# A change to a kernel

A Trainium2 kernel in raw Bass. Each change is traced through the code before it is run; then its result is given, and at the end why.

## The inputs

From the reference program:

~~~python
kernel_name = 'mk_prb_d2_jaxref_r8_0fd839'
~~~

The reference program's inputs, by name, type and shape:

~~~text
L0_attn_x: float32 [8, 512, 128]
L0_attn_W_qkv: float32 [128, 384]
L0_attn_W_proj: float32 [128, 128]
L0_attn_b_proj: float32 [128]
L0_attn_lambda_q1: float32 [4]
L0_attn_lambda_k1: float32 [4]
L0_attn_lambda_q2: float32 [4]
L0_attn_lambda_k2: float32 [4]
L0_attn_subln_w: float32 [8]
L0_ffn_weight: float32 [128, 128]
L0_ffn_bias: float32 [128]
L1_attn_w_qkv: float32 [128, 384]
L1_attn_w_proj: float32 [128, 128]
L1_ffn_k0: bool [256, 512]
L1_ffn_k1: bool [512, 512]
L1_ffn_k2: bool [512, 128]
L1_ffn_s0: float32 []
L1_ffn_s1: float32 []
L1_ffn_s2: float32 []
~~~

## The kernel

This version passes the check below. Parts that the changes do not touch are left out, as marked.

~~~python
from contextlib import ExitStack
import numpy as np
import concourse.bass as bass
from concourse import mybir
ALU = mybir.AluOpType
ACT = mybir.ActivationFunctionType
AX = mybir.AxisListType
F32 = mybir.dt.float32
F32R = mybir.dt.float32r
BF16 = mybir.dt.bfloat16
I32 = mybir.dt.int32
U8 = mybir.dt.uint8
P = 128
NSEQ, N, D = 8, 512, 128
T = N // P
H, HD = 16, 8
STEPS = 16
PARTS = 2
DQK = (4, 8)
MAPS = (2, 1)
ROWS = tuple(PARTS * PARTS * d for d in DQK)
TILES = (4, 2)
TILE_ROWS = (32, 64)
HEADS = (2 * H, H)
SCALE = (4 ** -0.5, 8 ** -0.5)
BOUND = (60.0, 84.0)
NORM_LIMIT = tuple(b * b * (1 - 2.0 ** -6) for b in BOUND)
VW = HD + 1
VHEAD = 2 * VW
VROW = (H - 1) * VHEAD + 32 + 2
FF = 512
NF = FF // P
BLOCK = 32
FP6_MAX = 7.5
SCALE_EPS = 1e-30
EPS = 1e-5
FLT_MAX = float(np.finfo(np.float32).max)
SQUARE_CLAMP = 2e19
LAMBDA_INIT = 0.8 - 0.6 * float(np.exp(-0.3 * 12))
RSQRT_SEED = float(0x5F3759DF)
NEWTON = 3
RSQRT_OPS = 2 + 3 * NEWTON
RSQRT_HALF = 2 + 3
WARM = 60
ORDER = ([("A", 0), ("B", 0), ("A", 1), ("B", 1), ("C", 0)] + [(kind, b - (kind == "C")) for b in range(2, 6) for kind in "ABC"]
         + [("A", 6), ("B", 6), ("A", 7), ("B", 7), ("C", 5), ("C", 6), ("C", 7)])
UNITS = len(ORDER)
INDEX = {unit: u for u, unit in enumerate(ORDER)}
TAKER = dict(x_t0="dve", x_t1="dve", q0="dve", k0="dve", v0="dve", q1="dve", k1="dve", v1="dve",
             qk_norm1="dve", w_t="dve", quant_t="dve", quant_mm="dve",
             project0="dve", project1="dve", ff0="act", ff1="act", ff1_b="act", ff2="act", ff2_b="act", ff_t="dve",
             fast="dve")
PE_ONLY = ("ff1", "ff2")
PROLOGUE = [*(("norm0", 0, part) for part in range(5)), ("fast_cols", 0), ("x_t0", 0), ("bound0", 0),
            ("fast", 0, "q", 0), ("fast", 0, "q", 1), ("fast", 0, "k", 0), ("q0", 0), ("k0", 0), ("exact0", 0)]
FAST = (("q", 0), ("q", 1), ("k", 0), ("k", 1))
IN_BRANCH = (*(("fast", 0, *f) for f in FAST[:3]), ("q0", 0), ("k0", 0))
OWN_BANK = {("fast", 0, "q", 0): 4, ("fast", 0, "q", 1): 2, ("fast", 0, "k", 0): 5, ("q0", 0): None}
FIRST = [
    {0: [("v0", 0)], 1: [("fast", 0, "k", 1)], 3: [("setup", 0)], 5: [("quant", 0, 0), ("quant", 0, 1)],
     6: [("quant", 0, 2), ("quant", 0, 3), ("quant", 0, 4)], 7: [("quant", 0, 5), ("quant", 0, 6), ("quant_t", 0), ("quant_w", 0)],
     9: [("take", 0, "A", 0), ("norm0", 1, 0)], 10: [("norm0", 1, 1)], 11: [("w_t", 0), ("regroup", 0, "A", 0)],
     12: [("bias", 0), ("quant_mm", 0)], 14: [("norm0", 1, 2), ("norm0", 1, 3)], 15: [("norm0", 1, 4), ("x_t0", 1)]},
    {0: [("q0", 1)], 1: [("take", 0, "A", 1)], 2: [("k0", 1), ("lambda", 0), ("regroup", 0, "A", 1)], 3: [("quant", 1, 0)],
     4: [("v0", 1), ("quant", 1, 1), ("quant", 1, 2)], 6: [("quant", 1, 3)], 7: [("quant", 1, 4)],
     9: [("exact0", 1), ("quant", 1, 5), ("take", 0, "B", 0), ("quant", 1, 6)], 10: [("regroup", 0, "B", 0)], 11: [("quant_t", 1)],
     12: [("bias", 1)], 13: [("quant_mm", 1)]},
    {1: [("take", 0, "B", 1), ("regroup", 0, "B", 1), ("combine", 0, 0)], 3: [("combine", 0, 1), ("combine", 0, 2)],
     4: [("combine", 0, 3)], 5: [("combine", 0, 4), ("combine", 0, 5)], 6: [("out_t0", 0), ("project0", 0), ("norm1", 0, 0)],
     8: [("norm1", 0, 1)], 9: [("take", 1, "A", 0), ("norm1", 0, 2), ("norm1", 0, 3)], 11: [("norm1", 0, 4), ("regroup", 1, "A", 0)],
     12: [("x_t1", 0)], 13: [("q1", 0)], 14: [("rope", 0, "q", 0), ("ff0", 0, 0)], 15: [("rope", 0, "q", 1), ("k1", 0)]},
    {0: [("take", 1, "A", 1), ("rope", 0, "k", 0)], 2: [("rope", 0, "k", 1), ("ff0", 0, 1)],
     3: [("qk_norm1", 0), ("norm0", 2, 0), ("norm0", 2, 1)], 4: [("v1", 0)], 5: [("exact1", 0)],
     6: [("ff0", 0, 2), ("norm0", 2, 2), ("ff0", 0, 3)], 7: [("norm0", 2, 3)], 8: [("norm0", 2, 4), ("x_t0", 2)],
     9: [("regroup", 1, "A", 1), ("take", 1, "B", 0), ("q0", 2)], 10: [("regroup", 1, "B", 0)], 11: [("k0", 2)],
     13: [("ff1", 0, 0), ("quant", 2, 0), ("quant", 2, 1), ("quant", 2, 2), ("quant", 2, 3), ("ff1_b", 0, 0)],
     14: [("ff1", 0, 1), ("quant", 2, 4)], 15: [("ff1_b", 0, 1), ("quant", 2, 5), ("quant", 2, 6)]},
    {1: [("ff1", 0, 2), ("take", 1, "B", 1), ("ff1_b", 0, 2)], 2: [("regroup", 1, "B", 1)],
     3: [("quant_t", 2), ("bias", 2), ("combine", 1, 0), ("combine", 1, 1), ("combine", 1, 2)], 4: [("quant_mm", 2)],
     5: [("combine", 1, 3)], 6: [("ff1", 0, 3), ("combine", 1, 4), ("ff1_b", 0, 3)], 7: [("exact0", 2), ("combine", 1, 5)],
     8: [("v0", 2)], 9: [("take", 0, "C", 0), ("out_t0", 1)], 10: [("regroup", 0, "C", 0), ("project0", 1), ("norm1", 1, 0)],
     11: [("norm1", 1, 1), ("norm1", 1, 2), ("norm1", 1, 3)], 12: [("norm1", 1, 4), ("ff2", 0), ("ff2_b", 0)], 14: [("x_t1", 1)],
     15: [("ff_t", 0)]},
]
LOOP = [
# ... lines 86 to 88 left out
     11: [("regroup", 0, "A", 0), ("project1", -2)], 12: [("exact1", -1)], 13: [("ff1", -1, 0), ("ff1_b", -1, 0), ("norm0", 1, 0)],
     14: [("ff1", -1, 1), ("norm0", 1, 1)], 15: [("ff1_b", -1, 1), ("norm0", 1, 2)]},
    {0: [("ff1", -1, 2), ("norm0", 1, 3)], 1: [("take", 0, "A", 1), ("norm0", 1, 4), ("ff1_b", -1, 2)],
     2: [("regroup", 0, "A", 1), ("x_t0", 1)], 3: [("quant", 1, 0)], 4: [("quant", 1, 1), ("q0", 1)],
     5: [("quant", 1, 2), ("quant", 1, 3)], 6: [("ff1", -1, 3), ("quant", 1, 4)], 7: [("ff1_b", -1, 3)], 8: [("k0", 1)],
     9: [("take", 0, "B", 0), ("quant", 1, 5)], 10: [("quant", 1, 6)], 11: [("regroup", 0, "B", 0), ("quant_t", 1)],
     12: [("bias", 1), ("quant_mm", 1)], 14: [("exact0", 1), ("ff2", -1)], 15: [("ff2_b", -1)]},
    {1: [("take", 0, "B", 1), ("ff_t", -1)], 2: [("regroup", 0, "B", 1)], 3: [("combine", 0, 0)], 4: [("v0", 1), ("combine", 0, 1)],
     5: [("combine", 0, 2), ("combine", 0, 3)], 7: [("combine", 0, 4), ("combine", 0, 5)], 8: [("out_t0", 0)],
     9: [("take", -1, "C", 0), ("regroup", -1, "C", 0), ("project0", 0), ("norm1", 0, 0)], 11: [("norm1", 0, 1), ("norm1", 0, 2)],
     13: [("norm1", 0, 3), ("norm1", 0, 4)], 14: [("x_t1", 0)]},
]
LAST = [
    {0: [("ff0", 5, 0)], 1: [("take", 4, "C", 1), ("ff0", 5, 1)], 2: [("regroup", 4, "C", 1), ("q1", 5), ("rope", 5, "q", 0)],
     3: [("out_t1", 4)], 4: [("ff0", 5, 2), ("rope", 5, "q", 1)], 5: [("k1", 5)], 7: [("rope", 5, "k", 0)],
     8: [("rope", 5, "k", 1), ("take", 6, "A", 0)], 9: [("ff0", 5, 3)], 10: [("v1", 5), ("regroup", 6, "A", 0)],
     11: [("qk_norm1", 5)], 12: [("project1", 4)], 13: [("exact1", 5), ("ff1", 5, 0), ("ff1_b", 5, 0), ("norm0", 7, 0)],
     14: [("norm0", 7, 1), ("ff1", 5, 1)], 15: [("ff1_b", 5, 1), ("norm0", 7, 2)]},
    {0: [("ff1", 5, 2), ("norm0", 7, 3)], 1: [("take", 6, "A", 1), ("norm0", 7, 4), ("ff1_b", 5, 2)],
     2: [("regroup", 6, "A", 1), ("quant", 7, 0), ("x_t0", 7)], 3: [("quant", 7, 1)],
     4: [("q0", 7), ("quant", 7, 2), ("quant", 7, 3), ("quant", 7, 4), ("quant", 7, 5)], 6: [("ff1", 5, 3)], 7: [("ff1_b", 5, 3)],
     8: [("k0", 7), ("bias", 7)], 10: [("quant", 7, 6)], 11: [("take", 6, "B", 0), ("regroup", 6, "B", 0), ("v0", 7)],
     12: [("exact0", 7), ("quant_t", 7)], 14: [("ff2", 5)]},
    {0: [("ff2_b", 5)], 1: [("take", 6, "B", 1)], 2: [("regroup", 6, "B", 1), ("v_move", 5), ("combine", 6, 0)],
     3: [("combine", 6, 1), ("combine", 6, 2), ("ff_t", 5)], 4: [("combine", 6, 3), ("quant_mm", 7)],
     5: [("combine", 6, 4), ("combine", 6, 5)], 6: [("out_t0", 6)], 7: [("project0", 6), ("norm1", 6, 0)], 9: [("take", 7, "A", 0)],
     10: [("norm1", 6, 1), ("norm1", 6, 2), ("norm1", 6, 3)], 11: [("norm1", 6, 4)], 12: [("regroup", 7, "A", 0), ("x_t1", 6)],
     13: [("q1", 6)], 14: [("rope", 6, "q", 0), ("rope", 6, "q", 1), ("ff0", 6, 0)], 15: [("k1", 6)]},
    {0: [("take", 7, "A", 1), ("regroup", 7, "A", 1)], 1: [("v1", 6)], 2: [("rope", 6, "k", 0), ("ff0", 6, 1)],
     4: [("rope", 6, "k", 1), ("qk_norm1", 6)], 5: [("ff0", 6, 2)], 6: [("exact1", 6), ("ff0", 6, 3)], 8: [("ff1", 6, 0)],
     9: [("take", 7, "B", 0), ("ff1_b", 6, 0)], 10: [("regroup", 7, "B", 0), ("ff1", 6, 1)], 12: [("ff1_b", 6, 1)],
     13: [("ff1", 6, 2)], 14: [("ff1_b", 6, 2)], 15: [("ff1", 6, 3), ("ff1_b", 6, 3)]},
    {1: [("take", 7, "B", 1), ("regroup", 7, "B", 1)], 2: [("v_move", 6), ("combine", 7, 0), ("combine", 7, 1)],
     3: [("ff2", 6), ("ff2_b", 6), ("combine", 7, 2), ("combine", 7, 3)], 4: [("combine", 7, 4), ("combine", 7, 5), ("ff_t", 6)],
     5: [("out_t0", 7)], 6: [("project0", 7), ("norm1", 7, 0)], 7: [("norm1", 7, 1)], 8: [("norm1", 7, 2)], 9: [("take", 5, "C", 0)],
     10: [("norm1", 7, 3), ("norm1", 7, 4), ("regroup", 5, "C", 0)], 11: [("x_t1", 7)], 12: [("q1", 7)],
     13: [("rope", 7, "q", 0), ("rope", 7, "q", 1)], 14: [("k1", 7), ("rope", 7, "k", 0)], 15: [("ff0", 7, 0)]},
    {1: [("take", 5, "C", 1), ("v1", 7)], 2: [("rope", 7, "k", 1), ("regroup", 5, "C", 1)], 3: [("qk_norm1", 7)], 4: [("out_t1", 5)],
     5: [("project1", 5)], 6: [("ff0", 7, 1)], 7: [("ff0", 7, 2)], 8: [("exact1", 7), ("take", 6, "C", 0)], 9: [("ff0", 7, 3)],
# ... lines 128 to 132 left out
EPILOGUE = [("take", 7, "C", 1), ("regroup", 7, "C", 1), ("out_t1", 7), ("project1", 7)]
def of_body(table, b):
    return {s: [(name, b + off, *args) for name, off, *args in items] for s, items in table.items()}
TABLE = [*FIRST, *(of_body(table, b) for b in range(2, 6) for table in LOOP), *LAST]
def is_job(item):
    return item[0] in TAKER and item[0] not in PE_ONLY
class Plan:
    def __init__(self):
        self.made, self.taken, self.before = {}, {}, {}
        n, last = dict(dve=0, act=0), None
        for item in [*PROLOGUE, *(item for table in TABLE for s in range(STEPS) for item in table.get(s, [])), *EPILOGUE]:
# ... lines 144 to 152 left out
PLAN = Plan()
class Unit:
    def __init__(self, u):
        self.u = u
        self.kind, self.b = ORDER[u]
        self.layer = 1 if self.kind == "C" else 0
        self.first_step = STEPS * u
        self.v = (0 if self.b in (0, 7) else 1) if self.layer == 0 else 1 if self.b in (5, 7) else 0
        self.stack = "D" if (self.kind, self.b) == ("C", 6) else self.kind
        self.times = 0 if self.stack == "D" else self.b - (self.stack == "C" and self.b == 7)
    def pairs(self, s):
        return [(2 * (self.first_step + s) + half) % 3 for half in range(2)]
    def slot(self, s):
        return (self.first_step + s) % 3
def values_free(layer, b):
    U = Unit(INDEX["C" if layer else "A", b])
    earlier = [u for u in range(U.u) if Unit(u).v == U.v]
    return STEPS * (earlier[-1] + 1) if earlier else 0
def rows(ap, n):
    return ap.unsqueeze(len(ap.shape)).broadcast_to(list(ap.shape) + [n])
def two_layers(nc, x_in, w_qkv0, w_proj0, b_proj0, lq1, lk1, lq2, lk2, subln, w_ffn0, b_ffn0,
               w_qkv1, w_proj1, k0, k1, k2, s0, s1, s2, rope, out):
    with ExitStack() as ctx:
        def sb(name, shape, dt):
            return ctx.enter_context(nc.sbuf_tensor(name, shape, dt))
        def sem(name):
            return ctx.enter_context(nc.semaphore(name))
        ps_s = ctx.enter_context(nc.psum_tensor("ps_s", [P, 6, N], F32))
        ps_pv = ctx.enter_context(nc.psum_tensor("ps_pv", [P, N], F32))
        ps_misc = ctx.enter_context(nc.psum_tensor("ps_misc", [P, N], F32))
# ... lines 183 to 191 left out
        xn = sb("xn", [P, T, D], F32)
        xn_t = sb("xn_t", [P, N], F32)
# ... lines 194 to 196 left out
        quant = sb("quant", [P, N], F32)
# ... lines 198 to 202 left out
        h1_hi = sb("h1_hi", [P, NF, N], F32R)
        h1_lo = sb("h1_lo", [P, NF, N], F32R)
        xn_hi, xn_lo = h1_hi[:, NF - 1, :], h1_lo[:, NF - 1, :]
        ident = sb("ident", [P, P], F32)
# ... lines 207 to 224 left out
        bias = sb("bias", [P, 2, D], F32)
# ... lines 226 to 243 left out
        parts_dram = nc.dram_tensor("parts_dram", [16, 2, 4 * P, N], F32, kind="Internal").ap()
# ... lines 245 to 262 left out
        norm_ops = [sem("norm_ops0"), sem("norm_ops1")]
# ... lines 264 to 268 left out
        bound0_ops = sem("bound0_ops")
        first_written = [sem("first_written_q"), sem("first_written_k")]
        parts_written = [[sem(f"parts_written{layer}_{i}") for i in "qk"] for layer in range(2)]
        xn_split = sem("xn_split")
        ff_split = sem("ff_split")
        v_moved = sem("v_moved")
        first_half = sem("first_half")
# ... lines 276 to 297 left out
        LN_OPS = 7 + RSQRT_OPS
        SPLIT_OPS = 2
        ROPE_OPS = 3
        QUANT_OPS = 13
        QUANT_AT = (0, 3, 4, 6, 8, 10, 12, 13)
        COMBINE_OPS = 7 + RSQRT_OPS
        SHIFT_OPS = 2
        BOUND_OPS, BOUND0_OPS = 8, 5
        GEN_USES = tuple(n * T + 1 for n in HEADS)
        W_DMAS, FF_DMAS = 20, 5
        SETUP_OPS = 23
        FAST_OPS = 6
        K_ONES = 16 * 6
        FIRST_WRITTEN = 16 * PARTS
        LOADED = (16 * 2 * TILES[0], 16 * 2 * TILES[1])
        HALF_LOADED = 16 * 3 * TILES[1]
        SHIFTED, HALF_SHIFTED = 16 * PARTS, 16 * PARTS * TILES[1]
        def loaded(U, times):
            return LOADED[U.layer] * (times + 1) - (16 * TILES[0] if U.stack == "A" else 0)
        TAKEN = dict(dve=job_taken, act=job_taken_act)
        def wait(eng, s, value):
            if value > 0:
                eng.wait_ge(s, value)
        def wait_taken(eng, item):
            e, n = PLAN.taken[item]
            eng.wait_ge(TAKEN[e], n)
        def own_instruction(eng):
            eng.sem_inc(waits_passed, 1)
        def operands(U):
            if U.stack == "C":
                return q_c, k_c, 0, 8
            return q_ab, k_ab, (4 if U.stack == "B" else 0), (8 if U.stack == "D" else 4)
        def flag_of(layer, b):
            p = 1 + b if layer == 1 else 0
            return flags[0:1, p:p + 1]
        def bank_of(item):
            if item in OWN_BANK:
                return ps_pv[:] if OWN_BANK[item] is None else ps_s[:, OWN_BANK[item], :]
            return ps_misc[:]
        def write(eng, layer, b, i, maps, written):
            eng.wait_ge(split_ops[layer], (2 * b + i + 1) * SPLIT_OPS)
            own_instruction(eng)
            n = P // MAPS[layer]
            for m in maps:
                r = slice(n * m, n * (m + 1))
                for a in range(PARTS):
                    parts = qk_parts[r, 0, a].unsqueeze(1).broadcast_to([n, PARTS, N]) if i == 0 else qk_parts[r, 1]
                    dst = parts_of(layer, b, i)[m, PARTS * a:PARTS * (a + 1)].rearrange("a p n -> p a n")
                    eng.dma_start(dst, parts.bitcast(F32)).then_inc(written, 16)
        def all_written(layer, i, times):
            return 16 * PARTS * (MAPS[layer] * times - (layer == 0))
        def parts_of(layer, b, i):
            return parts_dram[b + 8 * layer, i].rearrange("(s a p) n -> s a p n", s=MAPS[layer], a=PARTS * PARTS)
        def group(U, half):
            return U.stack if half is None else "DE"[half]
        def load(eng, U, i, half=None):
            layer, d = U.layer, DQK[U.layer]
            dst = operands(U)[i]
            slot, n = operands(U)[2:]
            if U.u == 0:
                eng.wait_ge(first_written[i], FIRST_WRITTEN)
            else:
                eng.wait_ge(parts_written[layer][i], all_written(layer, i, U.b + 1))
            own_instruction(eng)
            src = parts_of(layer, U.b, i)[1 if U.kind == "B" else 0].rearrange("a (d l g) n -> g (a d) l n", d=d, g=TILES[layer])
            first, n = (0, n) if half is None else (n // 2 * half, n // 2)
            if U.u == 0:
                first, n = 2, 2
            for g in range(TILES[layer]):
                r = TILE_ROWS[layer] * g
                eng.dma_start(dst[r:r + ROWS[layer], slot + first:slot + first + n].bitcast(F32),
                              src[g, :, first:first + n]).then_inc(first_k_loaded if (U.u, i) == (0, 1) else qk_loaded[group(U, half)], 16)
        def load_shift(eng, U, half=None):
            layer = U.layer
            q = operands(U)[0]
            slot, n = operands(U)[2:]
            eng.wait_ge(shift_ops[layer], SHIFT_OPS * (U.b + 1))
            own_instruction(eng)
            h0 = H if U.kind == "B" else 0
# ... lines 377 to 382 left out
                    r, h = TILE_ROWS[layer] * g + ROWS[layer] + i, n * g + n // 2 * half
                    eng.dma_start(q[r:r + 1, n // 2 * half:n // 2 * (half + 1)].bitcast(F32),
                                  shift[h:h + n // 2, i, :].bitcast(F32)).then_inc(shift_loaded[group(U, half)], 16)
        def unit(kind, b):
            return Unit(INDEX[kind, b])
        def own_values(place):
            return v_aug[:, place, :, 0:H * VHEAD].rearrange("p t (h e) -> p t h e", h=H)[:, :, :, VW:VW + HD]
        block = ctx.enter_context(nc.Block())
        @block.sync
        def _(sp):
# ... lines 393 to 396 left out
            def load_qk(U):
                load(sp, U, 0)
                load(sp, U, 1)
            def scores_done(U):
                sp.wait_ge(scores_made, 2 * U.first_step)
            def writes(layer, b):
                for i in range(2):
                    write(sp, layer, b, i, range(MAPS[layer]), parts_written[layer][i])
            def load_weights():
                sp.dma_start(w1_raw, w_qkv1[:, 0:2 * D]).then_inc(w_loaded, 16)
                sp.dma_start(w1_v[:], w_qkv1[:, 2 * D:3 * D]).then_inc(w_loaded, 16)
                sp.dma_start(wf_raw, w_ffn0).then_inc(w_loaded, 16)
                sp.dma_start(bias[:, 0, :], b_proj0.partition_broadcast(P)).then_inc(w_loaded, 16)
                sp.dma_start(bias[:, 1, :], b_ffn0.partition_broadcast(P)).then_inc(w_loaded, 16)
                for i, v in enumerate((lq1, lk1, lq2, lk2)):
                    sp.dma_start(lam_in[:, i, :], v.partition_broadcast(P)).then_inc(w_loaded, 16)
                for w, w_proj in ((wp0, w_proj0), (wp1, w_proj1)):
                    by_row = w_proj.rearrange("(a j e) d -> j a e d", j=4, e=HD)
                    for j in range(4):
                        sp.dma_start(w[32 * j:32 * j + 32, :], by_row[j]).then_inc(w_loaded, 16)
            def load_factors():
                for i, v in enumerate((s0, s1, s2)):
                    sp.dma_start(s_bc[:, i:i + 1], v.partition_broadcast(P)).then_inc(w_loaded, 16)
# ... lines 420 to 470 left out
            for half in range(2):
                scores_done(unit("B", 7) if half == 0 else unit("C", 5))
                U = unit("C", 6)
# ... lines 474 to 485 left out
        def _(pool):
            nc.gpsimd.memset(ident[:], 0.0).then_inc(pool_made, 1)
            pool.wait_ge(pool_made, 1)
            nc.gpsimd.affine_select(out=ident[:], in_=ident[:], compare_op=ALU.not_equal, fill=1.0, base=0,
                                    pattern=[[-1, P]], channel_multiplier=1).then_inc(pool_made, 1)
# ... lines 491 to 493 left out
            nc.gpsimd.memset(v_aug[:], 0.0).then_inc(pool_made, 1)
            pool.wait_ge(pool_made, 5)
            for h in range(2):
                own = v_aug[:, h, :, 0:H * VHEAD].rearrange("p t (h e) -> p t h e", h=H)
                nc.gpsimd.memset(own[:, :, :, VHEAD - 1:VHEAD], 1.0).then_inc(v_ones_made, 1)
            pool.wait_ge(w0_made, 4)
            nc.gpsimd.tensor_tensor(quant[:, 0:2 * D], w0_qk[:].rearrange("p i d -> p (i d)"), w0_qk[:].rearrange("p i d -> p (i d)"),
                                    ALU.mult).then_inc(w0_squared, 1)
            pool.dma_start(k0_u8, k0.rearrange("(a p) f -> p a f", p=P)).then_inc(ff_loaded, 16)
            pool.dma_start(k1_u8, k1.rearrange("(a p) f -> p a f", p=P)).then_inc(ff_loaded, 16)
            pool.dma_start(k2_u8, k2.rearrange("(a p) f -> p a f", p=P)).then_inc(ff_loaded, 16)
            pool.dma_start(trig[:], rope.rearrange("c p n -> p c n")).then_inc(ff_loaded, 16)
            pool.dma_start(sub_col[:], subln).then_inc(ff_loaded, 16)
            x_dram = x_in.rearrange("b (p t) d -> b p (t d)", t=T)
            for b in range(1, NSEQ):
                pool.dma_start(x_all[:, b], x_dram[b].rearrange("p (t d) -> p t d", t=T)).then_inc(x_loaded, 16)
            write(pool, 0, 0, 1, [0], first_written[1])
            load(pool, unit("A", 0), 1)
            def split_xn(b):
                wait_taken(pool, ("x_t1", b))
                own_instruction(pool)
                nc.gpsimd.tensor_copy(xn_hi, xn_t[:]).then_inc(xn_split, 1)
                pool.wait_ge(xn_split, 2 * b + 1)
                nc.gpsimd.tensor_tensor(xn_lo, xn_t[:], xn_hi.bitcast(F32), ALU.subtract).then_inc(xn_split, 1)
            def store(b):
                wait_taken(pool, ("project1", b))
                own_instruction(pool)
                pool.dma_start(out[b].rearrange("(p t) d -> p t d", t=T), x_all[:, b]).then_inc(stored, 16)
            def move_values(b):
                wait_taken(pool, ("v1", b))
                pool.wait_ge(pv_made, values_free(1, b))
                nc.gpsimd.tensor_copy(own_values(unit("C", b).v), x_all[:, b - 5].rearrange("p t (h e) -> p t h e", h=H)).then_inc(v_moved, 1)
            def run(items):
                for name, b, *_ in items:
                    if name == "v_move":
                        move_values(b)
                    elif name == "x_t1":
                        split_xn(b)
                    elif name == "project1":
                        store(b)
# ... lines 534 to 536 left out
            run(EPILOGUE)
            pool.wait_ge(stored, 16 * NSEQ)
        @block.scalar
        def _(act):
            def job(item):
                if not is_job(item) or PLAN.taken[item][0] != "act":
                    return
                name, b = item[:2]
                act.wait_ge(job_made, PLAN.made[item])
                if name in ("ff0", "ff1_b"):
                    wait(act, ff_split, 2 * (2 * NF * b + (0 if name == "ff0" else NF) + item[2]))
                    nc.scalar.activation(ff_out[:], ps_misc[:], ACT.Relu).then_inc(job_taken_act, 1)
                elif name == "ff2_b":
                    nc.scalar.mul(ff_out[:], ps_misc[:], small[:, 14:15]).then_inc(job_taken_act, 1)
# ... lines 551 to 558 left out
            def fast_weights(n):
                i, slot = "qk".index(FAST[n][0]), FAST[n][1]
                dst = fast_w[:, n * P:(n + 1) * P].rearrange("p (g r) -> p g r", g=TILES[0])[:, :, 0:ROWS[0]].rearrange("p g (a d) -> p g a d", d=DQK[0])
                src = w0_raw[:, i * D + slot * H:i * D + (slot + 1) * H].rearrange("p (g d) -> p g d", g=TILES[0])
                nc.scalar.copy(dst, src.unsqueeze(2).broadcast_to([P, TILES[0], PARTS * PARTS, DQK[0]])).then_inc(fast_w_made, 1)
            for n in range(3):
                fast_weights(n)
            for i in range(2):
                for m in range(2):
                    src = w0_raw[:, i * D:(i + 1) * D].rearrange("p (s l g d) -> p s d l g", s=2, l=4, g=4)
                    dst = w0_qk[:, i, :].rearrange("p (s d l g) -> p s d l g", d=4, s=2, g=4)
                    nc.scalar.copy(dst[:, m], src[:, m]).then_inc(w0_made, 1)
            fast_weights(3)
            act.wait_ge(job_made, PLAN.made["x_t0", 0])
# ... lines 573 to 582 left out
            for u in range(UNITS):
                U = Unit(u)
                for s in range(STEPS):
                    S = U.first_step + s
# ... lines 587 to 600 left out
        def _(pe):
            def transposes(dst, src):
                for t in range(T):
                    ins = nc.tensor.transpose(dst[:, t * P:(t + 1) * P], src(t), ident[:])
                return ins
            def in_columns(ps, w, x):
                for j in range(4):
                    c = slice(32 * j, 32 * j + 32)
                    ins = nc.tensor.matmul(ps[c, :], w[:, c], x, start=True, stop=True)
                return ins
            def products(ps, w, hi, lo, start, stop):
                nc.tensor.matmul(ps, w, hi, start=start, stop=False)
                return nc.tensor.matmul(ps, w, lo, start=False, stop=stop)
            def job(item):
                name, b, *args = item
                ps = bank_of(item)
                def after(*earlier):
                    wait_taken(pe, earlier)
                if PLAN.before[item] is not None:
# ... lines 620 to 623 left out
                    pe.wait_ge(setup_ops, SETUP_OPS - 2)
                    pe.wait_ge(quant_ops, 2 * QUANT_OPS)
                    ins = nc.tensor.transpose(ps[:, 0:P], quant[:, 0:P], ident[:])
                elif name in ("x_t0", "x_t1"):
                    pe.wait_ge(norm_ops[layer], (b + 1) * LN_OPS)
                    if item == ("x_t0", 0):
                        for t in range(T):
                            ins = nc.tensor.transpose((ps if t < T // 2 else ps_s[:, 1, :])[:, t * P:(t + 1) * P], xn[:, t, :], ident[:])
                    else:
                        ins = transposes(ps, lambda t: xn[:, t, :])
                elif name == "fast":
                    after("x_t0", b)
                    pe.wait_ge(first_half, 1)
                    n = FAST.index(tuple(args))
                    pe.wait_ge(fast_w_made, n + 1)
                    ins = in_columns(ps, fast_w[:, n * P:(n + 1) * P], xn_t[:])
                elif name in ("q0", "k0", "q1", "k1"):
                    after("x_t" + name[1], b)
                    if item == ("q0", 0):
                        pe.wait_ge(w0_made, 4)
                    w = (w0_qk if layer == 0 else w1_qk)[:, 0 if name[0] == "q" else 1, :]
                    ins = in_columns(ps, w, xn_t[:])
                elif name in ("v0", "v1"):
                    after("x_t" + name[1], b)
                    w = (w0_v if layer == 0 else w1_v)[:]
                    for t in range(T):
                        ins = in_columns(ps[:, t * P:(t + 1) * P], xn_t[:, t * P:(t + 1) * P], w)
# ... lines 651 to 684 left out
            def heads_within(layer, b):
                if layer == 0:
                    pe.wait_ge(bound0_ops, BOUND0_OPS)
                else:
                    pe.wait_ge(bound_ops, BOUND_OPS * (b + 1))
                own_instruction(pe)
                return pe.value_load(flag_of(layer, b))
# ... lines 692 to 714 left out
            def scores(U, s):
                S = U.first_step + s
# ... lines 717 to 729 left out
            def pv(U, s):
                S = U.first_step + s
# ... lines 732 to 745 left out
            def run(items, holds=None):
                for item in items:
                    if item[0] in TAKER:
                        job(item)
                    elif item[0] in ("exact0", "exact1"):
                        exact_max(int(item[0][-1]), item[1], holds)
                    elif item[0] == "bound0":
                        pe.wait_ge(ones_made, 1)
                        pe.wait_ge(w0_squared, 1)
                        nc.tensor.matmul(ps_s[0:32, 3, 0:2 * D], ff_out[:, 0:32], quant[:, 0:2 * D], start=True, stop=True).then_inc(w0_summed, 1)
            def warm(n):
                for _ in range(n):
                    nc.tensor.transpose(ps_s[:, 0, 0:P], ident[:], ident[:])
# ... lines 759 to 762 left out
            for u in range(UNITS):
                U = Unit(u)
# ... lines 765 to 794 left out
        def _(dve):
            last = []
            def settled():
                if last:
                    dve.wait_ge(*last)
# ... lines 800 to 853 left out
                def step(ins):
                    ins.then_inc(quant_ops, 1)
                    done[0] += 1
                    last[:] = quant_ops, base + done[0]
                    dve.wait_ge(*last)
# ... lines 859 to 910 left out
            def square(b, i):
                hi = qk_parts[:, i, 0, :].bitcast(F32)
                nc.vector.tensor_tensor(qk_sq[:, i, :], hi, hi, ALU.mult).then_inc(bound_ops, 1)
                last[:] = bound_ops, BOUND_OPS * b + i + 1
            finished = [0]
            preps = [[1, 1], [0, 0]]
            def parts_free(layer, i):
                for other in range(2):
                    if preps[other][i]:
                        dve.wait_ge(parts_written[other][i], all_written(other, i, preps[other][i]))
                    if other == 0 and preps[0][i] == 1:
                        dve.wait_ge(first_written[i], FIRST_WRITTEN)
                preps[layer][i] += 1
# ... lines 924 to 940 left out
            def split_ff(name, b, f):
                hi, lo = ((h0_hi, h0_lo) if name == "ff0" else (h1_hi, h1_lo))
                hi, lo = hi[:, f, :], lo[:, f, :]
                n = 2 * (2 * NF * b + (0 if name == "ff0" else NF) + f)
                wait_taken(dve, (name, b, f))
                settled()
                nc.vector.tensor_copy(hi, ff_out[:]).then_inc(ff_split, 1)
                dve.wait_ge(ff_split, n + 1)
                nc.vector.tensor_tensor(lo, ff_out[:], hi.bitcast(F32), ALU.subtract).then_inc(ff_split, 1)
                last[:] = ff_split, n + 2
            def job(item):
# ... lines 952 to 964 left out
                settled()
                def taken(ins):
                    ins.then_inc(job_taken, 1)
                    last[:] = job_taken, n
                if name == "w_t":
                    taken(nc.vector.tensor_copy(wf_t[:], ps[:, 0:P]))
                elif item == ("x_t0", 0):
                    taken(nc.vector.tensor_copy(xn_t[:, 0:N // 2], ps[:, 0:N // 2]))
                elif name in ("x_t0", "x_t1"):
                    taken(nc.vector.tensor_copy(xn_t[:], ps))
                elif name == "quant_t":
                    taken(nc.vector.tensor_copy(quant_t[:], ps))
                elif name == "fast":
# ... lines 978 to 1004 left out
                    taken(nc.vector.tensor_copy(own_values(unit("C" if layer else "A", b).v), ps.rearrange("p (t h e) -> p t h e", t=T, h=H)))
# ... lines 1006 to 1029 left out
            def fast_operand(n):
                i, slot = "qk".index(FAST[n][0]), FAST[n][1]
                dve.wait_ge(fast_rounded, n + 1)
                return nc.vector.scalar_tensor_tensor((q_ab, k_ab)[i][:, slot, :], bank_of(("fast", 0, *FAST[n])), fast_low[:, i:i + 1],
                                                      fast_hi[:, n, :].bitcast(F32), ALU.mult, ALU.add)
            def first_parts():
                for n in range(3):
                    fast_operand(n).then_inc(job_taken, 1)
                for i, name in enumerate(("q0", "k0")):
                    ps, (hi, lo) = bank_of((name, 0)), (qk_parts[:, i, a, :] for a in range(PARTS))
                    dve.wait_ge(job_made, PLAN.made[name, 0])
                    dve.wait_ge(first_hi, i + 1)
                    nc.vector.tensor_tensor(lo, ps, hi.bitcast(F32), ALU.subtract).then_inc(split_ops[0], SPLIT_OPS)
                    dve.wait_ge(split_ops[0], (i + 1) * SPLIT_OPS)
                    dve.sem_inc(job_taken, 1)
            def fast_columns():
                settled()
                nc.vector.tensor_reduce(fast[:, 0:32], ident[:].rearrange("p (g r) -> p r g", g=TILES[0]), AX.X, ALU.add).then_inc(fast_ops, 1)
                dve.wait_ge(fast_ops, 1)
                nc.vector.tensor_reduce(fast_low[:, 0:1], fast[:, 8:16], AX.X, ALU.add).then_inc(fast_ops, 1)
                nc.vector.tensor_reduce(fast_low[:, 1:2], fast[:, 4:12], AX.X, ALU.add).then_inc(fast_ops, 1)
                nc.vector.memset(fast_ones[:, 0:1], 0.0).then_inc(fast_ops, 1)
                nc.vector.tensor_reduce(fast_ones[:, 1:2], fast[:, 16:18], AX.X, ALU.add).then_inc(fast_ops, 1)
                dve.wait_ge(fast_ops, 5)
                nc.vector.tensor_scalar(fast_sign, fast_low, -2.0, 1.0, ALU.mult, ALU.add).then_inc(fast_ops, 1)
                last[:] = fast_ops, FAST_OPS
# ... lines 1056 to 1120 left out
            def add_bias(b):
                settled()
                two = bias[:, 0, :].unsqueeze(1).broadcast_to([P, T, D])
                nc.vector.tensor_tensor(x_all[:, b], x_all[:, b], two, ALU.add).then_inc(bias_added, 1)
                last[:] = bias_added, b + 1
            def take_pair(b, kind, pr):
                u = INDEX[kind, b]
                dve.wait_ge(pv_made, STEPS * u + 8 * (pr + 1))
                settled()
                nc.vector.transpose(pv_sb[:], ps_pv[:]).then_inc(pv_taken, 1)
                last[:] = pv_taken, 2 * u + pr + 1
            def regroup(b, kind, pr):
                G = 2 * INDEX[kind, b] + pr
                v = pv_sb[:].rearrange("p (c r) -> p c r", r=BLOCK)[:, :, 0:2 * VW].rearrange("p c (o e) -> p c o e", o=2)
                dst = heads[:, 0 if kind == "A" else 1].rearrange("p t d -> p (t d)")
                dst = dst.rearrange("p (c a o e) -> p a c o e", a=2, o=2, e=HD)[:, pr]
                settled()
                nc.vector.reciprocal(recip[:], v[:, :, :, HD]).then_inc(recip_ops, 1)
                dve.wait_ge(recip_ops, G + 1)
                nc.vector.tensor_tensor(dst, v[:, :, :, 0:HD], rows(recip[:], HD), ALU.mult).then_inc(regroup_ops, 1)
                last[:] = regroup_ops, G + 1
            def turn_out(layer, b):
                settled()
                src = quant[:] if layer == 0 else heads[:, 1].rearrange("p t d -> p (t d)")
                nc.vector.transpose(out_t[:], src).then_inc(out_made[layer], 1)
                last[:] = out_made[layer], b + 1
            done = [0]
            def setup(ins):
                ins.then_inc(setup_ops, 1)
                done[0] += 1
                last[:] = setup_ops, done[0]
            def setup_first():
                dve.wait_ge(pool_made, 2)
                for m in range(2):
                    setup(nc.vector.tensor_reduce(head_mask[:, m * H:(m + 1) * H].rearrange("p (g l) -> p g l", g=TILES[0]),
                                                  ident[:].rearrange("p (s d l g) -> p s g l d", s=2, l=4, g=TILES[0])[:, m], AX.X, ALU.add))
                setup(nc.vector.tensor_reduce(head_mask[:, 32:48].rearrange("p (g l) -> p g l", g=TILES[1]),
                                              ident[:].rearrange("p (d l g) -> p g l d", l=8, g=TILES[1]), AX.X, ALU.add))
                settled()
                for m in range(2):
                    setup(nc.vector.tensor_copy(head_sel[:, m * H:(m + 1) * H], head_mask[:, 32:48]))
# ... lines 1162 to 1195 left out
            def setup_lambda():
                settled()
                dve.wait_ge(lam_exped, 1)
                setup(nc.vector.tensor_tensor(small[:, 6:7], small[:, 5:6], small[:, 4:5], ALU.subtract))
                settled()
                setup(nc.vector.tensor_scalar(small[:, 8:9], small[:, 6:7], LAMBDA_INIT, None, ALU.subtract))
                assert done[0] == SETUP_OPS, done[0]
            def run(items):
                for item in items:
                    name, b, *args = item
                    if is_job(item):
                        job(item)
                    elif name in ("norm0", "norm1"):
                        layer_norm(int(name[-1]), b, *args)
                    elif name == "quant":
                        quantise(b + 1 if b else 0, xn[:].rearrange("p t d -> p (t d)"), N, *args)
                    elif name == "quant_w":
                        for part in range(7):
                            quantise(1, wf_raw, D, part)
                    elif name == "combine":
                        combine(b, *args)
                    elif name in ("exact0", "exact1"):
                        exact_max(int(name[-1]), b)
                    elif name == "rope":
                        rope(b, *args)
                    elif name == "bias":
                        add_bias(b)
                    elif name == "take":
                        take_pair(b, *args)
                    elif name == "regroup":
                        regroup(b, *args)
                    elif name in ("out_t0", "out_t1"):
                        turn_out(int(name[-1]), b)
                    elif name == "bound0":
                        bound0()
                    elif name == "fast_cols":
                        fast_columns()
                    elif name == "setup":
                        setup_rest()
                    elif name == "lambda":
                        setup_lambda()
# ... lines 1237 to 1248 left out
def rope_table():
    inv_freq = (1.0 / np.float32(10000.0) ** (np.arange(0, HD, 2, dtype=np.float32) / np.float32(HD))).astype(np.float32)
    token = (np.arange(P)[None, :] * T + np.arange(T)[:, None]).reshape(-1).astype(np.float32)
    angle = (token[None, :] * inv_freq[:, None]).astype(np.float32).astype(np.float64)
    table = np.stack([np.cos(angle), np.sin(angle)]).astype(np.float32)
    table = np.repeat(table, 2 * H, axis=1)
    even = np.arange(P) // H % 2 == 0
    table[1, even] = -table[1, even]
    return np.ascontiguousarray(table)
_INS = ['L0_attn_x', 'L0_attn_W_qkv', 'L0_attn_W_proj', 'L0_attn_b_proj', 'L0_attn_lambda_q1', 'L0_attn_lambda_k1',
        'L0_attn_lambda_q2', 'L0_attn_lambda_k2', 'L0_attn_subln_w', 'L0_ffn_weight', 'L0_ffn_bias', 'L1_attn_w_qkv',
        'L1_attn_w_proj', 'L1_ffn_k0', 'L1_ffn_k1', 'L1_ffn_k2', 'L1_ffn_s0', 'L1_ffn_s1', 'L1_ffn_s2', 'rope']
def kernel(**inputs):
# ... lines 1262 to 1266 left out
    given['L0_attn_subln_w'] = _np.tile(_np.asarray(given['L0_attn_subln_w']), H).reshape(P, 1)
# ... lines 1268 to 1270 left out
    arrays, args = {}, []
    for name in _INS:
        a = _np.ascontiguousarray(given[name])
        arrays[f"in_{name}_dram"] = a
        args.append(nc.dram_tensor(f"in_{name}_dram", a.shape, _mybir.dt.from_np(a.dtype), kind="ExternalInput").ap())
    out = nc.dram_tensor("out_0_dram", (NSEQ, N, D), _mybir.dt.float32, kind="ExternalOutput").ap()
# ... lines 1277 to 1280 left out
~~~

## The check

Each version is built for the chip and then run in the instruction-level simulator with its race detector on. The run must end, and the outputs must be finite and agree with the reference within bounds. A version can fail by a data race, a semaphore race, a deadlock, NaN or inf, wrong values, a read of memory that it has not written, or a refusal by the build. The simulator fills memory that was never written with NaN and refuses most reads of bytes that still belong to an earlier tile. The race detector takes semaphore waits and drains, with what follows from them, as order. Queue order serves between TensorE's matmuls and transposes, except in the row-tile case below; on another engine it does not order a compute instruction's write after an earlier compute instruction's read, whatever the distance. It also counts as data races, when nothing orders them, two engines on one PSUM bank and 32-partition quadrant, reads included; two matmuls from different row tiles of one tiling mode into one bank and quadrant; and two Pool instructions in which different Q7 cores both read or both write the same 16 partitions, the cores being counted from each operand's start partition. A wait on an engine's compute instruction covers its earlier compute instructions. Most reads of SBUF or PSUM bytes last written under another tensor's name are refused, padding included.

## Change 1, to the kernel above

~~~diff
--- before.py
+++ after.py
@@ -46,7 +46,7 @@
          + [("A", 6), ("B", 6), ("A", 7), ("B", 7), ("C", 5), ("C", 6), ("C", 7)])
 UNITS = len(ORDER)
 INDEX = {unit: u for u, unit in enumerate(ORDER)}
-TAKER = dict(x_t0="dve", x_t1="dve", q0="dve", k0="dve", v0="dve", q1="dve", k1="dve", v1="dve",
+TAKER = dict(x_t0="dve", q0="dve", k0="dve", v0="dve", q1="dve", k1="dve", v1="dve",
              qk_norm1="dve", w_t="dve", quant_t="dve", quant_mm="dve",
              project0="dve", project1="dve", ff0="act", ff1="act", ff1_b="act", ff2="act", ff2_b="act", ff_t="dve",
              fast="dve")
@@ -60,7 +60,7 @@
     {0: [("v0", 0)], 1: [("fast", 0, "k", 1)], 3: [("setup", 0)], 5: [("quant", 0, 0), ("quant", 0, 1)],
      6: [("quant", 0, 2), ("quant", 0, 3), ("quant", 0, 4)], 7: [("quant", 0, 5), ("quant", 0, 6), ("quant_t", 0), ("quant_w", 0)],
      9: [("take", 0, "A", 0), ("norm0", 1, 0)], 10: [("norm0", 1, 1)], 11: [("w_t", 0), ("regroup", 0, "A", 0)],
-     12: [("bias", 0), ("quant_mm", 0)], 14: [("norm0", 1, 2), ("norm0", 1, 3)], 15: [("norm0", 1, 4), ("x_t0", 1)]},
+     12: [("bias", 0), ("quant_mm", 0)], 14: [("norm0", 1, 2), ("norm0", 1, 3)], 15: [("norm0", 1, 4), ("turn0", 1, 0), ("turn0", 1, 1)]},
     {0: [("q0", 1)], 1: [("take", 0, "A", 1)], 2: [("k0", 1), ("lambda", 0), ("regroup", 0, "A", 1)], 3: [("quant", 1, 0)],
      4: [("v0", 1), ("quant", 1, 1), ("quant", 1, 2)], 6: [("quant", 1, 3)], 7: [("quant", 1, 4)],
      9: [("exact0", 1), ("quant", 1, 5), ("take", 0, "B", 0), ("quant", 1, 6)], 10: [("regroup", 0, "B", 0)], 11: [("quant_t", 1)],
@@ -68,10 +68,10 @@
     {1: [("take", 0, "B", 1), ("regroup", 0, "B", 1), ("combine", 0, 0)], 3: [("combine", 0, 1), ("combine", 0, 2)],
      4: [("combine", 0, 3)], 5: [("combine", 0, 4), ("combine", 0, 5)], 6: [("out_t0", 0), ("project0", 0), ("norm1", 0, 0)],
      8: [("norm1", 0, 1)], 9: [("take", 1, "A", 0), ("norm1", 0, 2), ("norm1", 0, 3)], 11: [("norm1", 0, 4), ("regroup", 1, "A", 0)],
-     12: [("x_t1", 0)], 13: [("q1", 0)], 14: [("rope", 0, "q", 0), ("ff0", 0, 0)], 15: [("rope", 0, "q", 1), ("k1", 0)]},
+     12: [("turn1", 0, 0), ("turn1", 0, 1)], 13: [("q1", 0)], 14: [("rope", 0, "q", 0), ("ff0", 0, 0)], 15: [("rope", 0, "q", 1), ("k1", 0)]},
     {0: [("take", 1, "A", 1), ("rope", 0, "k", 0)], 2: [("rope", 0, "k", 1), ("ff0", 0, 1)],
      3: [("qk_norm1", 0), ("norm0", 2, 0), ("norm0", 2, 1)], 4: [("v1", 0)], 5: [("exact1", 0)],
-     6: [("ff0", 0, 2), ("norm0", 2, 2), ("ff0", 0, 3)], 7: [("norm0", 2, 3)], 8: [("norm0", 2, 4), ("x_t0", 2)],
+     6: [("ff0", 0, 2), ("norm0", 2, 2), ("ff0", 0, 3)], 7: [("norm0", 2, 3)], 8: [("norm0", 2, 4), ("turn0", 2, 0), ("turn0", 2, 1)],
      9: [("regroup", 1, "A", 1), ("take", 1, "B", 0), ("q0", 2)], 10: [("regroup", 1, "B", 0)], 11: [("k0", 2)],
      13: [("ff1", 0, 0), ("quant", 2, 0), ("quant", 2, 1), ("quant", 2, 2), ("quant", 2, 3), ("ff1_b", 0, 0)],
      14: [("ff1", 0, 1), ("quant", 2, 4)], 15: [("ff1_b", 0, 1), ("quant", 2, 5), ("quant", 2, 6)]},
@@ -79,7 +79,7 @@
      3: [("quant_t", 2), ("bias", 2), ("combine", 1, 0), ("combine", 1, 1), ("combine", 1, 2)], 4: [("quant_mm", 2)],
      5: [("combine", 1, 3)], 6: [("ff1", 0, 3), ("combine", 1, 4), ("ff1_b", 0, 3)], 7: [("exact0", 2), ("combine", 1, 5)],
      8: [("v0", 2)], 9: [("take", 0, "C", 0), ("out_t0", 1)], 10: [("regroup", 0, "C", 0), ("project0", 1), ("norm1", 1, 0)],
-     11: [("norm1", 1, 1), ("norm1", 1, 2), ("norm1", 1, 3)], 12: [("norm1", 1, 4), ("ff2", 0), ("ff2_b", 0)], 14: [("x_t1", 1)],
+     11: [("norm1", 1, 1), ("norm1", 1, 2), ("norm1", 1, 3)], 12: [("norm1", 1, 4), ("ff2", 0), ("ff2_b", 0)], 14: [("turn1", 1, 0), ("turn1", 1, 1)],
      15: [("ff_t", 0)]},
 ]
 LOOP = [
@@ -89,14 +89,14 @@
      11: [("regroup", 0, "A", 0), ("project1", -2)], 12: [("exact1", -1)], 13: [("ff1", -1, 0), ("ff1_b", -1, 0), ("norm0", 1, 0)],
      14: [("ff1", -1, 1), ("norm0", 1, 1)], 15: [("ff1_b", -1, 1), ("norm0", 1, 2)]},
     {0: [("ff1", -1, 2), ("norm0", 1, 3)], 1: [("take", 0, "A", 1), ("norm0", 1, 4), ("ff1_b", -1, 2)],
-     2: [("regroup", 0, "A", 1), ("x_t0", 1)], 3: [("quant", 1, 0)], 4: [("quant", 1, 1), ("q0", 1)],
+     2: [("regroup", 0, "A", 1), ("turn0", 1, 0), ("turn0", 1, 1)], 3: [("quant", 1, 0)], 4: [("quant", 1, 1), ("q0", 1)],
      5: [("quant", 1, 2), ("quant", 1, 3)], 6: [("ff1", -1, 3), ("quant", 1, 4)], 7: [("ff1_b", -1, 3)], 8: [("k0", 1)],
      9: [("take", 0, "B", 0), ("quant", 1, 5)], 10: [("quant", 1, 6)], 11: [("regroup", 0, "B", 0), ("quant_t", 1)],
      12: [("bias", 1), ("quant_mm", 1)], 14: [("exact0", 1), ("ff2", -1)], 15: [("ff2_b", -1)]},
     {1: [("take", 0, "B", 1), ("ff_t", -1)], 2: [("regroup", 0, "B", 1)], 3: [("combine", 0, 0)], 4: [("v0", 1), ("combine", 0, 1)],
      5: [("combine", 0, 2), ("combine", 0, 3)], 7: [("combine", 0, 4), ("combine", 0, 5)], 8: [("out_t0", 0)],
      9: [("take", -1, "C", 0), ("regroup", -1, "C", 0), ("project0", 0), ("norm1", 0, 0)], 11: [("norm1", 0, 1), ("norm1", 0, 2)],
-     13: [("norm1", 0, 3), ("norm1", 0, 4)], 14: [("x_t1", 0)]},
+     13: [("norm1", 0, 3), ("norm1", 0, 4)], 14: [("turn1", 0, 0), ("turn1", 0, 1)]},
 ]
 LAST = [
     {0: [("ff0", 5, 0)], 1: [("take", 4, "C", 1), ("ff0", 5, 1)], 2: [("regroup", 4, "C", 1), ("q1", 5), ("rope", 5, "q", 0)],
@@ -105,14 +105,14 @@
      11: [("qk_norm1", 5)], 12: [("project1", 4)], 13: [("exact1", 5), ("ff1", 5, 0), ("ff1_b", 5, 0), ("norm0", 7, 0)],
      14: [("norm0", 7, 1), ("ff1", 5, 1)], 15: [("ff1_b", 5, 1), ("norm0", 7, 2)]},
     {0: [("ff1", 5, 2), ("norm0", 7, 3)], 1: [("take", 6, "A", 1), ("norm0", 7, 4), ("ff1_b", 5, 2)],
-     2: [("regroup", 6, "A", 1), ("quant", 7, 0), ("x_t0", 7)], 3: [("quant", 7, 1)],
+     2: [("regroup", 6, "A", 1), ("quant", 7, 0), ("turn0", 7, 0), ("turn0", 7, 1)], 3: [("quant", 7, 1)],
      4: [("q0", 7), ("quant", 7, 2), ("quant", 7, 3), ("quant", 7, 4), ("quant", 7, 5)], 6: [("ff1", 5, 3)], 7: [("ff1_b", 5, 3)],
      8: [("k0", 7), ("bias", 7)], 10: [("quant", 7, 6)], 11: [("take", 6, "B", 0), ("regroup", 6, "B", 0), ("v0", 7)],
      12: [("exact0", 7), ("quant_t", 7)], 14: [("ff2", 5)]},
     {0: [("ff2_b", 5)], 1: [("take", 6, "B", 1)], 2: [("regroup", 6, "B", 1), ("v_move", 5), ("combine", 6, 0)],
      3: [("combine", 6, 1), ("combine", 6, 2), ("ff_t", 5)], 4: [("combine", 6, 3), ("quant_mm", 7)],
      5: [("combine", 6, 4), ("combine", 6, 5)], 6: [("out_t0", 6)], 7: [("project0", 6), ("norm1", 6, 0)], 9: [("take", 7, "A", 0)],
-     10: [("norm1", 6, 1), ("norm1", 6, 2), ("norm1", 6, 3)], 11: [("norm1", 6, 4)], 12: [("regroup", 7, "A", 0), ("x_t1", 6)],
+     10: [("norm1", 6, 1), ("norm1", 6, 2), ("norm1", 6, 3)], 11: [("norm1", 6, 4)], 12: [("regroup", 7, "A", 0), ("turn1", 6, 0), ("turn1", 6, 1)],
      13: [("q1", 6)], 14: [("rope", 6, "q", 0), ("rope", 6, "q", 1), ("ff0", 6, 0)], 15: [("k1", 6)]},
     {0: [("take", 7, "A", 1), ("regroup", 7, "A", 1)], 1: [("v1", 6)], 2: [("rope", 6, "k", 0), ("ff0", 6, 1)],
      4: [("rope", 6, "k", 1), ("qk_norm1", 6)], 5: [("ff0", 6, 2)], 6: [("exact1", 6), ("ff0", 6, 3)], 8: [("ff1", 6, 0)],
@@ -121,7 +121,7 @@
     {1: [("take", 7, "B", 1), ("regroup", 7, "B", 1)], 2: [("v_move", 6), ("combine", 7, 0), ("combine", 7, 1)],
      3: [("ff2", 6), ("ff2_b", 6), ("combine", 7, 2), ("combine", 7, 3)], 4: [("combine", 7, 4), ("combine", 7, 5), ("ff_t", 6)],
      5: [("out_t0", 7)], 6: [("project0", 7), ("norm1", 7, 0)], 7: [("norm1", 7, 1)], 8: [("norm1", 7, 2)], 9: [("take", 5, "C", 0)],
-     10: [("norm1", 7, 3), ("norm1", 7, 4), ("regroup", 5, "C", 0)], 11: [("x_t1", 7)], 12: [("q1", 7)],
+     10: [("norm1", 7, 3), ("norm1", 7, 4), ("regroup", 5, "C", 0)], 11: [("turn1", 7, 0), ("turn1", 7, 1)], 12: [("q1", 7)],
      13: [("rope", 7, "q", 0), ("rope", 7, "q", 1)], 14: [("k1", 7), ("rope", 7, "k", 0)], 15: [("ff0", 7, 0)]},
     {1: [("take", 5, "C", 1), ("v1", 7)], 2: [("rope", 7, "k", 1), ("regroup", 5, "C", 1)], 3: [("qk_norm1", 7)], 4: [("out_t1", 5)],
      5: [("project1", 5)], 6: [("ff0", 7, 1)], 7: [("ff0", 7, 2)], 8: [("exact1", 7), ("take", 6, "C", 0)], 9: [("ff0", 7, 3)],
@@ -269,6 +269,7 @@
         bound0_ops = sem("bound0_ops")
         first_written = [sem("first_written_q"), sem("first_written_k")]
         parts_written = [[sem(f"parts_written{layer}_{i}") for i in "qk"] for layer in range(2)]
+        turned = [sem("turned0"), sem("turned1")]
         xn_split = sem("xn_split")
         ff_split = sem("ff_split")
         v_moved = sem("v_moved")
@@ -383,6 +384,11 @@
                     r, h = TILE_ROWS[layer] * g + ROWS[layer] + i, n * g + n // 2 * half
                     eng.dma_start(q[r:r + 1, n // 2 * half:n // 2 * (half + 1)].bitcast(F32),
                                   shift[h:h + n // 2, i, :].bitcast(F32)).then_inc(shift_loaded[group(U, half)], 16)
+        def wait_turned(eng, layer, b):
+            if (layer, b) == (0, 0):
+                wait_taken(eng, ("x_t0", 0))
+            else:
+                eng.wait_ge(turned[layer], 16 * (b + layer))
         def unit(kind, b):
             return Unit(INDEX[kind, b])
         def own_values(place):
@@ -510,7 +516,7 @@
             write(pool, 0, 0, 1, [0], first_written[1])
             load(pool, unit("A", 0), 1)
             def split_xn(b):
-                wait_taken(pool, ("x_t1", b))
+                wait_turned(pool, 1, b)
                 own_instruction(pool)
                 nc.gpsimd.tensor_copy(xn_hi, xn_t[:]).then_inc(xn_split, 1)
                 pool.wait_ge(xn_split, 2 * b + 1)
@@ -524,10 +530,10 @@
                 pool.wait_ge(pv_made, values_free(1, b))
                 nc.gpsimd.tensor_copy(own_values(unit("C", b).v), x_all[:, b - 5].rearrange("p t (h e) -> p t h e", h=H)).then_inc(v_moved, 1)
             def run(items):
-                for name, b, *_ in items:
+                for name, b, *args in items:
                     if name == "v_move":
                         move_values(b)
-                    elif name == "x_t1":
+                    elif name == "turn1" and args[0] == 1:
                         split_xn(b)
                     elif name == "project1":
                         store(b)
@@ -624,13 +630,10 @@
                     pe.wait_ge(setup_ops, SETUP_OPS - 2)
                     pe.wait_ge(quant_ops, 2 * QUANT_OPS)
                     ins = nc.tensor.transpose(ps[:, 0:P], quant[:, 0:P], ident[:])
-                elif name in ("x_t0", "x_t1"):
-                    pe.wait_ge(norm_ops[layer], (b + 1) * LN_OPS)
-                    if item == ("x_t0", 0):
-                        for t in range(T):
-                            ins = nc.tensor.transpose((ps if t < T // 2 else ps_s[:, 1, :])[:, t * P:(t + 1) * P], xn[:, t, :], ident[:])
-                    else:
-                        ins = transposes(ps, lambda t: xn[:, t, :])
+                elif name == "x_t0":
+                    pe.wait_ge(norm_ops[0], LN_OPS)
+                    for t in range(T):
+                        ins = nc.tensor.transpose((ps if t < T // 2 else ps_s[:, 1, :])[:, t * P:(t + 1) * P], xn[:, t, :], ident[:])
                 elif name == "fast":
                     after("x_t0", b)
                     pe.wait_ge(first_half, 1)
@@ -638,13 +641,13 @@
                     pe.wait_ge(fast_w_made, n + 1)
                     ins = in_columns(ps, fast_w[:, n * P:(n + 1) * P], xn_t[:])
                 elif name in ("q0", "k0", "q1", "k1"):
-                    after("x_t" + name[1], b)
+                    wait_turned(pe, layer, b)
                     if item == ("q0", 0):
                         pe.wait_ge(w0_made, 4)
                     w = (w0_qk if layer == 0 else w1_qk)[:, 0 if name[0] == "q" else 1, :]
                     ins = in_columns(ps, w, xn_t[:])
                 elif name in ("v0", "v1"):
-                    after("x_t" + name[1], b)
+                    wait_turned(pe, layer, b)
                     w = (w0_v if layer == 0 else w1_v)[:]
                     for t in range(T):
                         ins = in_columns(ps[:, t * P:(t + 1) * P], xn_t[:, t * P:(t + 1) * P], w)
@@ -970,8 +973,6 @@
                     taken(nc.vector.tensor_copy(wf_t[:], ps[:, 0:P]))
                 elif item == ("x_t0", 0):
                     taken(nc.vector.tensor_copy(xn_t[:, 0:N // 2], ps[:, 0:N // 2]))
-                elif name in ("x_t0", "x_t1"):
-                    taken(nc.vector.tensor_copy(xn_t[:], ps))
                 elif name == "quant_t":
                     taken(nc.vector.tensor_copy(quant_t[:], ps))
                 elif name == "fast":
@@ -1129,6 +1130,13 @@
                 settled()
                 nc.vector.transpose(pv_sb[:], ps_pv[:]).then_inc(pv_taken, 1)
                 last[:] = pv_taken, 2 * u + pr + 1
+            def turn(layer, b, part):
+                settled()
+                for a in (2 * part, 2 * part + 1):
+                    for f in range(4):
+                        dst = xn_t[32 * f:32 * f + 32].rearrange("p (t a c) -> p a t c", t=T, a=4)[:, a]
+                        nc.vector.transpose(dst, xn[32 * a:32 * a + 32, :, 32 * f:32 * f + 32]).then_inc(turned[layer], 1)
+                last[:] = turned[layer], 16 * (b + layer - 1) + 8 * (part + 1)
             def regroup(b, kind, pr):
                 G = 2 * INDEX[kind, b] + pr
                 v = pv_sb[:].rearrange("p (c r) -> p c r", r=BLOCK)[:, :, 0:2 * VW].rearrange("p c (o e) -> p c o e", o=2)
@@ -1224,6 +1232,8 @@
                         take_pair(b, *args)
                     elif name == "regroup":
                         regroup(b, *args)
+                    elif name in ("turn0", "turn1"):
+                        turn(int(name[-1]), b, *args)
                     elif name in ("out_t0", "out_t1"):
                         turn_out(int(name[-1]), b)
                     elif name == "bound0":
~~~

### Trace

**1. The hunks, in order.**
- `TAKER` loses `x_t1`; `x_t0` stays for the prologue item.
- `FIRST`, `LOOP`, `LAST`: each `("x_t0", b≥1)` and `("x_t1", b)` becomes `("turnL", b, 0), ("turnL", b, 1)` in the same step.
- New semaphores `turned[0]`, `turned[1]`.
- `wait_turned`: waits for `turned[layer] >= 16 * (b + layer)`, or for the take of `("x_t0", 0)`.
- Pool `split_xn` uses `wait_turned`, and is triggered by `turn1` part 1.
- PE: the transposes of `xn` into `ps_misc` go, except for `("x_t0", 0)`; `q`, `k`, `v` jobs use `wait_turned`.
- DVE: the copy `tensor_copy(xn_t[:], ps)` goes.
- DVE: new `turn`, eight 32×32-block transposes per part, from `xn` to `xn_t`, and its dispatch in `run`.

**2. Layout.** The old path gave `xn_t[d, t*128 + p] = xn[p, t, d]`. The new `dst` is partitions 32f..32f+31, columns `t*128 + a*32 + c`, shape [32, 4, 32]. The source is partitions 32a..32a+31, features 32f..32f+31, shape [32, 4, 32]. Block t gives `dst[j, t, c] = xn[32a+c, t, 32f+j]`, which is d = 32f+j, p = 32a+c. Part 0 covers a = 0, 1 and part 1 covers a = 2, 3. The 16 destinations are disjoint and fill `xn_t`.

**3. Legality.** Both operands are SBUF F32 with dimensions divisible by 32, which fits what the Trainium skill, "VectorE: DVE Perf Modes", says of the DVE transpose: 32×32 blocks, SBUF result. Each has one input, so the two-input quadrant hang cannot arise. Partitions come from dim 0, starting at 0, 32, 64 or 96. For a ≠ f the input and output start in different quadrants; whether a transpose may do so, the Trainium skill does not say. The point stays open and the verdict does not rest on it.

**4. Counts.** Each part adds 8.
- Layer 0, b = 1: `last` is 8, then 16; consumers wait 16. At b = 7: 104, then 112; the wait is 112, and seven turns give 112.
- Layer 1, b = 0: 8, then 16; wait 16. At b = 3: 64. At b = 7: 128, from eight turns.

Only DVE increments `turned`, in order, so each threshold names one instruction. `xn_split` thresholds `2 * b + 1` hold, since `split_xn` still runs once per b. No count is unreachable.

**5. `xn` as source.** The removed PE wait on `norm_ops` is replaced by `settled()`, which waits on the last recorded DVE instruction; a wait on it covers the earlier ones, including the norm's write of `xn`. `turn` sets `last`, so a following norm that begins with `settled()` is ordered after the transposes. The body of `layer_norm` is left out.

**6. Waits that went with the removed job.** The old job was a chain: PE passed `if PLAN.before[item] is not None:`, issued its transposes and raised `job_made`; DVE copied into `xn_t` after that. That chain put the write of `xn_t` after every earlier PE matmul reading `xn_t`. `turn` holds only `settled()`. The question is whether each earlier reader of `xn_t` is still ordered before the overwrite.

**7. PE readers `q`, `k`, `v`.** All three are taken by DVE. In the printed first-unit path DVE does `dve.wait_ge(job_made, PLAN.made[name, 0])` before taking; the general wait in `job` is left out.
- `turn0(1)` (unit 0, step 15) follows DVE's takes of `v0(0)`, `fast k 1`, `w_t`, `quant_mm(0)`.
- `turn1(0)` (unit 2, step 12) follows `q0(1)`, `k0(1)`, `v0(1)`, `project0(0)`.
- `turn1(1)` (unit 4, step 14) follows `v0(2)` at step 8.
- `turn1(7)` follows `v1(6)` and `project0(7)`.

These readers are closed by DVE's own takes.

**8. Readers of layer 1 feeding `ff0`.** `split_xn(b)` on Pool reads `xn_t` twice: `tensor_copy(xn_hi, xn_t[:])` and `tensor_tensor(xn_lo, xn_t[:], ...)`, raising `xn_split` to 2b+2. No printed DVE line waits on `xn_split`. The order must come through PE's `ff0` job, whose lines are left out, then ACT's take, then DVE's `split_ff` with `wait_taken(dve, (name, b, f))`. For `turn0(2)` (unit 3, step 8): `ff0(0,0)` was made at unit 2 step 14, and DVE later takes `k1(0)`, `qk_norm1(0)` and `v1(0)`, all made by PE after `ff0(0,0)`. If `ff0` waits for `xn_split` = 2, as its operands `xn_hi` and `xn_lo` require, then DVE's take of `k1(0)` follows Pool's two reads. `ff0` reads the split copies and not `xn_t` on this reading. For `turn0(7)` (`LAST` unit 1, step 2): `ff0(5,0)` at `LAST` unit 0 step 0, then takes of `q1(5)`, `k1(5)`, `v1(5)`. For `turn1(7)`: `ff0(6,0)`, then `k1(6)`, `v1(6)`. In `LOOP`, `exact1(-1)` and `ff1(-1,0)` precede `turn0`, and `ff1` needs all four `ff0`; DVE's `split_ff` for `ff1_b` follows. Pool's reads are covered.

**9. Pool's writes to `xn_hi`, `xn_lo`.** These alias `h1_hi[:, 3]` and `h1_lo[:, 3]`, which DVE writes in `split_ff("ff1_b", b, 3)` and PE reads in `ff2_b`. Formerly `wait_taken(pool, ("x_t1", b))` sat behind PE's transposes, hence behind earlier `ff2` matmuls. Now Pool is ordered only after DVE work up to `turn1`.
- `split_xn(0)`: no earlier `ff2`.
- Loop: `ff2(-1)`, `ff2_b(-1)` in the second table, then `ff_t(-1)` taken by DVE at step 1 of the third, before `turn1` at step 14. Closed.
- `split_xn(6)`, `split_xn(7)`: `ff_t(5)` and `ff_t(6)` are taken by DVE first. Closed.
- `split_xn(1)`: unit 4 has step 12 `("norm1", 1, 4), ("ff2", 0), ("ff2_b", 0)`, step 14 `turn1(1)`, step 15 `("ff_t", 0)`.

**10. Following `split_xn(1)`.** The last DVE-taken job before step 14 is `project0(1)` at step 10, earlier on PE than `ff2(0)`. `ff2` is in `PE_ONLY`; `ff2_b` is taken by ACT with `nc.scalar.mul(ff_out[:], ps_misc[:], ...)`. `split_ff` names only `ff0` and the `ff1_b` counts, so no printed DVE line waits for `ff2_b(0)` before `ff_t(0)` at step 15. The last `take` is at step 9, waiting on `pv_made` of an earlier unit. DVE thus reaches `turned[1]` = 32 with no wait that follows PE's `ff2(0)` or `ff2_b(0)`. Pool's `wait_turned(pool, 1, 1)` passes, and `tensor_copy(xn_hi, ...)` overwrites `h1_hi[:, 3]`, with `xn_lo` overwriting `h1_lo[:, 3]`. Pool's other waits near there, in `store` and `move_values`, belong to later items. The `ff2` matmul lines are left out; `h1_hi` and `h1_lo` are filled for f = 0..3 with no printed reader, and `ff2` follows `ff1_b(0, 3)` in the table. Pool's write has no order against that PE read.

**11. PSUM.** Dropping a job from the `ps_misc` chain leaves each remaining job behind its predecessor through `PLAN.before`, whose construction is left out.

**12. Weighing.** Layout and counts agree. The cross-quadrant transpose is an open question that would show at build, but no printed line refuses it. The missing edge at `split_xn(1)` is absent on every schedule, since the detector goes by waits and not by timing. Wrong values in `ff2_b(0)` would rank after it. The forecast is a data race on `h1_hi[:, 3]` and `h1_lo[:, 3]` between Pool and PE.

Verdict before the run: it fails with a data race (chance of passing: 10 in 100).

### Result

The version failed with a data race.

~~~text
RaceCondition: Single-core race (core 0)
WRITE(h1_hi) without proper synchronization with prior op READ(h1_hi) which is PE instruction #927, but this WRITE is only synchronized with PE instructions through #904.
Prior Instruction I-4713 :  PE Matmult out=[dt.float32@ps_misc_set:[[512, 128], [1, 512]]] in=[dt.float32r@h1_hi_set+1536:[[2048, 128], [1, 512]], dt.float32r@k2_w_set+384:[[512, 128], [1, 128]]] start_tensor_calc=False stop_tensor_calc=False tile_size=(128, 128) tile_position=(0, 0) 
Current Instruction I-669 :  PL TensorCopy out=[dt.float32r@h1_hi_set+1536:[[2048, 128], [1, 512]]] in=[dt.float32@xn_t_set:[[512, 128], [1, 512]]]  update:S[xn_split]++1
~~~

## Trying a fix

Step 10 found it: the message's read is PE #927, a k2_w matmul on h1_hi+1536; the write is Pool I-669 into xn_hi, ordered only through PE #904. Pool needs the ff2_b(b-1) take; placed in split_xn, that covers every later b and leaves DVE unheld.

~~~diff
--- before.py
+++ after.py
@@ -518,4 +518,6 @@
             def split_xn(b):
                 wait_turned(pool, 1, b)
+                if b:
+                    wait_taken(pool, ("ff2_b", b - 1))
                 own_instruction(pool)
                 nc.gpsimd.tensor_copy(xn_hi, xn_t[:]).then_inc(xn_split, 1)
~~~

ACT takes ff2_b only after its job_made wait, so Pool's two writes follow both the ff2 and ff2_b matmuls. In the table ff2_b(b-1) precedes turn1(b) for every b, so no cycle is seen. No count changes. The new risk is another order lost with the old transpose job, in left-out lines, or wrong values after this point; the earlier turns had already run, which makes both less likely. Chance of passing: 82 in 100.

The patched version passed the check.

The run confirms that Pool's wait for ACT's `ff2_b` take clears the race, and that the kernel then passes; the patched version was not run on a chip. The patch cures the fault. The fault asks only that PE's matmuls be done, so "Pool needs the ff2_b(b-1) take" is stricter than the rule: for b = 1 the take also holds Pool behind ACT's scaling. For later b, `ff_t(b-1)` was already taken before `turn1(b)`, so step 9 found the order there without it. PE's lines for `ff2` and `ff2_b` and the building of `PLAN` are left out, and the try rests on them. The printed code shows no second place to mend.

## Why change 1 failed

The check decides it: a write is ordered after another engine's earlier read by semaphore waits and drains, with what follows from them. Before the change, `wait_taken(pool, ("x_t1", b))` gave that order, since PE issued those transposes after the `ff2` matmuls.

A chip is exposed too: the Trainium skill, "Trainium Architecture — The Big Picture", has engines synchronise only through semaphores, so a late matmul could read `xn_t` values (not run).

The trace in hindsight. Steps 9 and 10 decided it, by the right cause.

Two phrases in step 10 are false. "`pv_made` of an earlier unit": `("take", 0, "C", 0)` belongs to unit 4 itself and waits for 16 × 4 + 8 = 72; it still precedes step 12. "no printed reader": `split_ff` reads `hi.bitcast(F32)`, and `split_xn` reads `xn_hi`.

Steps 5 to 11 rested in part on left-out lines. The message confirms step 10's inferred PE read of `h1_hi`; `h1_lo` is likely exposed alike but is not named. The patched version keeps `turn`, so the build and simulator accept step 3's cross-quadrant transposes; on a chip, not run.

To carry over. When a step moves from one engine to another and its waiters switch to a new semaphore, list every buffer those waiters read or write, aliases included. Check for each b that every conflicting access which the old wait put earlier is still ordered before them, by the new wait or another, since hand-placed tables differ from the loop body.
